# A change to a kernel

A Trainium2 kernel in raw Bass. Each change is traced through the code before it is run; then its result is given, and at the end why.

## The inputs

From the reference program:

~~~python
kernel_name = 'mk_recurrent_d1_jaxref_r8_5a8500'
~~~

The reference program's inputs, by name, type and shape:

~~~text
L0_attn_x: float32 [16, 512, 128]
L0_attn_time_maa_k: float32 [128]
L0_attn_time_maa_v: float32 [128]
L0_attn_time_maa_r: float32 [128]
L0_attn_time_decay: float32 [16]
L0_attn_time_faaaa: float32 [16]
L0_attn_Wr: float32 [128, 128]
L0_attn_br: float32 [128]
L0_attn_Wk: float32 [128, 128]
L0_attn_bk: float32 [128]
L0_attn_Wv: float32 [128, 128]
L0_attn_bv: float32 [128]
L0_attn_Wo: float32 [128, 128]
L0_attn_bo: float32 [128]
L0_ffn_gate_W: float32 [8, 128]
L0_ffn_w1_e: float32 [8, 128, 512]
L0_ffn_w3_e: float32 [8, 128, 512]
L0_ffn_w2_e: float32 [8, 512, 128]
L0_ffn_w1_s: float32 [8, 128, 64]
L0_ffn_w3_s: float32 [8, 128, 64]
L0_ffn_w2_s: float32 [8, 64, 128]
~~~

## The kernel

This version passes the check below. Parts that the changes do not touch are left out, as marked.

~~~python
from contextlib import ExitStack
import numpy as np
import concourse.bass as bass
from concourse import mybir
F32, F16, I32 = mybir.dt.float32, mybir.dt.float16, mybir.dt.int32
ALU = mybir.AluOpType
ACT = mybir.ActivationFunctionType
AX = mybir.AxisListType.X
P = 128
HEADS, HD = 16, 8
Q = 32
CH = P // Q
HPG = Q // HD
SEQ = 512
TPS = SEQ // P
EXPERTS, WIDTH = 8, 512
FC = WIDTH // P
EW = 3 * WIDTH
UNIT = 256
XS = SEQ + 2
SW = 2.0 ** 8
SA = 2.0 ** 8
SS = 2.0 ** 4
SY = 2.0 ** 6
CONST = {}
def constants(routed):
# ... lines 27 to 46 left out
    for name, a in parts.items():
        a = np.asarray(a, np.float32)
        CONST[name] = (at, a.shape[1])
        at += a.shape[1]
        out.append(a)
    return np.concatenate(out, 1)
def build(nc, nb, x, decay, per_head, maa, wT, bias, bias_rows, gateT, w1e, w3e, w2e, w1s, w3s, w2s, const, out):
    NTOK = nb * SEQ
    NT = NTOK // P
    SHARED = NTOK // UNIT
    ROUTED = 2 * NTOK // UNIT + EXPERTS - 1
    NU = SHARED + ROUTED
    NG = nb // 4
    NA = TPS * NG
    TPU = UNIT // P
    NTHR = NTOK // UNIT
    rows_in = nc.dram_tensor("sorted_rows", (ROUTED * UNIT, P), F32, kind="Internal").ap()
    rows_out = nc.dram_tensor("sorted_results", (ROUTED * UNIT, P), F32, kind="Internal").ap()
    ctx = ExitStack()
    with ctx:
        def sb(name, shape, dt=F32):
            return ctx.enter_context(nc.sbuf_tensor(name, shape, dt))
        def carve(*regions):
            left = [[r, 0] for r in regions]
            def take(shape, dt=F32):
                n = int(np.prod(shape[1:]))
                words = n if dt != F16 else n // 2
                for r in left:
                    if r[1] + words <= r[0].shape[1]:
                        v = r[0][:, r[1]:r[1] + words]
                        r[1] += words
                        break
                else:
                    raise ValueError("no room")
                if dt != F32:
                    v = v.bitcast(dt)
                names = "abc"[:len(shape) - 1]
                if len(names) > 1:
                    v = v.rearrange(f"p ({' '.join(names)}) -> p {' '.join(names)}", **dict(zip(names, shape[1:])))
                return v
            return take
        sems, waited = {}, {}
        def sem(name):
            if name not in sems:
                sems[name] = ctx.enter_context(nc.semaphore(name))
            return sems[name]
        def done(instruction, name, n=1):
            instruction.then_inc(sem(name), n)
        def wait(eng, name, n):
            key = (str(eng.engine), name)
            if n > waited.get(key, 0):
                waited[key] = n
                eng.wait_ge(sem(name), n)
        cst = sb("cst", [P, const.shape[1]])
        def C(name):
            at, n = CONST[name]
            return cst[:, at:at + n]
# ... lines 104 to 109 left out
        stage = sb("stage", [P, 2, EW])
        ffn = sb("ffn", [P, NT, P])
        before = sb("before", [P, P], F16)
        ones16 = sb("ones16", [P, P], F16)
# ... lines 114 to 121 left out
        psum = [ctx.enter_context(nc.psum_tensor(f"bank{i}", [P, 512], F32)) for i in range(8)]
        NXB = 3
# ... lines 124 to 132 left out
        NYB = 3
        ybuf = sb("ybuf", [P, NYB, TPU, P])
        take = carve(ffn[:, NT // 2:, :].rearrange("p a b -> p (a b)"))
        lg = take([P, NT, EXPERTS])
        ta = take([P, NT, EXPERTS])
# ... lines 138 to 142 left out
        zsum = sb("zsum", [P, NT])
        gates = [sb(f"gates{k}", [P, NT]) for k in range(2)]
        incl = take([P, EXPERTS, NT])
        posn = take([P, NT, EXPERTS])
# ... lines 147 to 198 left out
        NUM = 3
# ... lines 200 to 207 left out
        yl = take([P, 2, 512], F16)
        picked = [take([P, 2, 4, P]) for k in range(2)]
        xin = take([P, 2, 4, P])
        mo = take([P, 2, 4, P])
        gt = take([P, 2, 512])
        res = take([P, 2, 512])
# ... lines 214 to 216 left out
        block = ctx.enter_context(nc.Block())
        pe, act, dve, pool, sp = {}, {}, {}, {}, {}
        V, A, T, G = nc.vector, nc.scalar, nc.tensor, nc.gpsimd
        def rep(ap, n):
            return ap.unsqueeze(2).to_broadcast([ap.shape[0], ap.shape[1], n])
        def rep_mid(ap, n):
            return ap.unsqueeze(1).to_broadcast([ap.shape[0], n, ap.shape[1]])
        def sp_start():
            for b in range(nb):
                done(nc.sync.dma_start(rows[:, b * TPS:(b + 1) * TPS, :], x_rows[b]), f"x_in{b}", 16)
                if b == 0:
                    done(nc.sync.dma_start(cst[:, :], const), "const_in", 16)
                    done(nc.sync.dma_start(gate32[:, :], gateT), "gate_in", 16)
                    for dst, src in ((dec, decay), (hdc, per_head), (mx, maa), (w32, wT), (brk, bias)):
                        done(nc.sync.dma_start(dst[:], src), "small_in", 16)
        def expert_of(k):
            return (k - 1) % (EXPERTS + 1)
        def sp_weights(k):
            s, e = k % 2, expert_of(k)
            if k >= 2:
                wait(nc.sync, "w_lo", k - 1)
            w1, w3, w2 = (w1s, w3s, w2s) if e == EXPERTS else (w1e[e], w3e[e], w2e[e])
            for i, w in enumerate((w1, w3, w2)):
                dst = stage[:, s, i * WIDTH:(i + 1) * WIDTH]
                if e == EXPERTS and i < 2:
                    w = w.rearrange("n d f -> d n f")
                    dst = dst.rearrange("p (n f) -> p n f", n=8)
                elif i == 2:
                    w = (w.rearrange("n f d -> (n f) d") if e == EXPERTS else w).rearrange("(c p) d -> p c d", p=P)
                    dst = dst.rearrange("p (c d) -> p c d", d=P)
                done(nc.sync.dma_start(dst, w), f"w_in{s}", 16)
        def sp_zero():
            wait(nc.sync, "zeros", 1)
            n = ROUTED * UNIT
            z = zero_rows
            flat = rows_in.rearrange("(p a) d -> p (a d)", p=P)
            width, at = flat.shape[1], 0
            while at < width:
                k = min(z.shape[1], width - at)
                done(nc.sync.dma_start(flat[:, at:at + k], z[:, 0:k]), "zeroed", 16)
                at += k
        zero_rows = ffn[:, 0:NT // 2, :].rearrange("p a b -> p (a b)")
        zero_dmas = -(-ROUTED * UNIT // (NT // 2 * P))
        def dve_prologue():
            done(V.memset(ffn[:, 0:NT // 2, :], 0.0), "zeros")
            wait(V, "const_in", 16)
            done(V.tensor_copy(before[:, :], C("before")), "tri")
            done(V.memset(ones16[:, :], 1.0), "tri")
            wait(V, "gate_in", 16)
            done(V.tensor_scalar(gate32[:, :], gate32[:, :], SW, None, ALU.mult), "gate_s")
            wait(V, "gate_s", 1)
            done(V.tensor_copy(gateh[:, :], gate32[:, :]), "gate_s")
            wait(V, "gate_s", 2)
            done(V.tensor_tensor(gatel[:, :], gate32[:, :], gateh[:, :], ALU.subtract), "gate_s")
        def pool_prologue():
            for t in (xh, xl):
                for b in range(nb):
                    done(G.memset(t[:, b * XS:b * XS + 2], 0.0), "zero_cols")
        def dve_stats(b):
            wait(V, f"x_in{b}", 16)
            for t in range(b * TPS, (b + 1) * TPS):
                done(V.bn_stats(stats[:, t, :], rows[:, t, :]), "bn")
            wait(V, "bn", (b + 1) * TPS)
            for t in range(b * TPS, (b + 1) * TPS):
                done(V.bn_aggr(mv[:, t, :], stats[:, t, :]), "mv")
            wait(V, "mv", (b + 1) * TPS)
            done(V.tensor_scalar(vare[:, b * TPS:(b + 1) * TPS], mv[:, b * TPS:(b + 1) * TPS, 1], 1e-5, None,
                                 ALU.add), "vare")
        def act_std(b):
            wait(A, "vare", b + 1)
            done(A.activation(std[:, b * TPS:(b + 1) * TPS], vare[:, b * TPS:(b + 1) * TPS], ACT.Sqrt), "std")
        def dve_norm(b):
            wait(V, "std", b + 1)
            done(V.reciprocal(rstd[:, b * TPS:(b + 1) * TPS], std[:, b * TPS:(b + 1) * TPS]), "rstd")
            wait(V, "rstd", b + 1)
            for t in range(b * TPS, (b + 1) * TPS):
                done(V.tensor_scalar(rows[:, t, :], rows[:, t, :], mv[:, t, 0:1], rstd[:, t:t + 1],
                                     ALU.subtract, ALU.mult), "normed")
        def pe_flip(b):
            wait(T, "const_in", 16)
            wait(T, "normed", (b + 1) * TPS)
            if b >= 4:
                wait(T, "x_lo", b - 3)
            for t in range(TPS):
                i = T.transpose(psum[b % 4][:, t * P:(t + 1) * P], rows[:, b * TPS + t, :], C("ident"))
            done(i, "flipped")
        def act_flip(b):
            wait(A, "flipped", b + 1)
            done(A.copy(xh[:, b * XS + 2:(b + 1) * XS], psum[b % 4][:, :]), "x_hi")
        def dve_flip(b):
            wait(V, "x_hi", b + 1)
            done(V.tensor_tensor(xl[:, b * XS + 2:(b + 1) * XS], psum[b % 4][:, :], xh[:, b * XS + 2:(b + 1) * XS],
                                 ALU.subtract), "x_lo")
        def pe_gate(b):
            wait(T, "gate_s", 3)
            wait(T, "x_lo", b + 1)
            for t in range(TPS):
                at = b * XS + 2 + t * P
                o = psum[7][:, (b * TPS + t) * EXPERTS:(b * TPS + t + 1) * EXPERTS]
                T.matmul(o, xh[:, at:at + P], gateh[:, :], start=True, stop=False)
                T.matmul(o, xh[:, at:at + P], gatel[:, :], start=False, stop=False)
                i = T.matmul(o, xl[:, at:at + P], gateh[:, :], start=False, stop=True)
            done(i, "logits")
        def act_split_w(k):
            s, e = k % 2, expert_of(k)
            wait(A, "w_scaled", k + 1)
            done(A.copy(wh[:, e * EW:(e + 1) * EW], stage[:, s, :]), "w_hi")
        def pool_split_w(k):
            s, e = k % 2, expert_of(k)
            wait(G, f"w_in{s}", 48 * (k // 2 + 1))
            done(G.tensor_scalar(stage[:, s, :], stage[:, s, :], SW, None, ALU.mult), "w_scaled")
            wait(G, "w_scaled", k + 1)
            wait(G, "w_hi", k + 1)
            done(G.tensor_tensor(wl[:, e * EW:(e + 1) * EW], stage[:, s, :], wh[:, e * EW:(e + 1) * EW],
                                 ALU.subtract), "w_lo")
        def dve_route():
            n = [0]
            def link(i):
                n[0] += 1
                done(i, "route")
                wait(V, "route", n[0])
# ... lines 338 to 341 left out
            for k in range(2):
                link(V.tensor_reduce(top[k][:, :], cur[:, :, :], AX, ALU.max))
                link(V.tensor_tensor(ta[:, :, :], cur[:, :, :], rep(top[k][:, :], EXPERTS), ALU.is_equal))
                link(V.tensor_tensor(ta[:, :, :], ta[:, :, :], rank, ALU.mult))
                link(V.tensor_reduce(tc_[:, :], ta[:, :, :], AX, ALU.max))
                link(V.tensor_tensor(oh[k][:, :, :], rep(tc_[:, :], EXPERTS), rank, ALU.is_equal))
                if k == 0:
                    link(V.scalar_tensor_tensor(tb[:, :, :], oh[0][:, :, :], -3e38, lg[:, :, :], ALU.mult, ALU.add))
                    cur = tb
            link(V.tensor_tensor(chosen[:, :, :], oh[0][:, :, :], oh[1][:, :, :], ALU.add))
            done(V.tensor_tensor(ta[:, :, :], lg[:, :, :], rep(top[0][:, :], EXPERTS), ALU.subtract), "shifted")
            done(V.tensor_tensor(tc_[:, :], top[1][:, :], top[0][:, :], ALU.subtract), "shifted")
            wait(V, "counts", 1)
            for e in range(EXPERTS):
                i = V.tensor_tensor_scan(
                    incl[:, e, :], C("ones").to_broadcast([P, NT]),
                    psum[1][:, 0:NT * EXPERTS].rearrange("p (t e) -> p e t", e=EXPERTS)[:, e, :],
                    0.0, ALU.mult, ALU.add)
                done(i, "scanned")
            wait(V, "scanned", EXPERTS)
            link(V.tensor_tensor(over[:, :, :], rep(incl[:, :, NT - 1], NTHR),
                                 rep_mid(C("units")[:, 0:NTHR], EXPERTS), ALU.is_gt))
            link(V.tensor_reduce(room[:, :], over[:, :, :], AX, ALU.add))
            link(V.tensor_scalar(room[:, :], room[:, :], float(UNIT), None, ALU.mult))
            link(V.tensor_tensor_scan(ends[:, :], C("ones").to_broadcast([P, EXPERTS]), room[:, :], 0.0,
                                      ALU.mult, ALU.add))
            link(V.tensor_tensor(begins[:, :], ends[:, :], room[:, :], ALU.subtract))
            link(V.tensor_tensor(eun[:, :, 1:EXPERTS], rep(C("units")[:, 0:ROUTED], EXPERTS - 1),
                                 rep_mid(begins[:, 1:EXPERTS], ROUTED), ALU.is_ge))
            link(V.tensor_reduce(eidf[:, :], eun[:, :, 1:EXPERTS], AX, ALU.add))
            done(V.tensor_copy(eid[:, :], eidf[:, :]), "unit_experts")
            tot = psum[1][:, 0:NT * EXPERTS].rearrange("p (t e) -> p t e", e=EXPERTS)
            cum = psum[0][:, 0:NT * EXPERTS].rearrange("p (t e) -> p t e", e=EXPERTS)
            link(V.tensor_tensor(posn[:, :, :], incl[:, :, :].rearrange("p e t -> p t e"), tot, ALU.subtract))
            link(V.tensor_tensor(posn[:, :, :], posn[:, :, :], cum, ALU.add))
            link(V.tensor_tensor(posn[:, :, :], posn[:, :, :], rep_mid(begins[:, :], NT), ALU.add))
            for k in range(2):
                link(V.tensor_tensor(tb[:, :, :], posn[:, :, :], oh[k][:, :, :], ALU.mult))
                link(V.tensor_reduce(posf[:, :], tb[:, :, :], AX, ALU.add))
                done(V.tensor_copy(pos[k][:, :], posf[:, :]), "places")
                wait(V, "places", k + 1)
            wait(V, "exps", 2)
            link(V.tensor_reduce(zsum[:, :], ta[:, :, :], AX, ALU.add))
            link(V.reciprocal(zsum[:, :], zsum[:, :]))
            done(V.tensor_scalar(gates[0][:, :], zsum[:, :], 0.5, None, ALU.mult), "gates")
            wait(V, "gates", 1)
            done(V.tensor_tensor(gates[1][:, :], tc_[:, :], gates[0][:, :], ALU.mult), "gates")
        def act_route():
            wait(A, "shifted", 2)
            done(A.activation(ta[:, :, :], ta[:, :, :], ACT.Exp, scale=1.0 / SW), "exps")
            done(A.activation(tc_[:, :], tc_[:, :], ACT.Exp, scale=1.0 / SW), "exps")
        ROUTE_CHOSEN = 1 + 5 * 2 + 1 + 1
        def pe_route():
            wait(T, "tri", 2)
            wait(T, "route", ROUTE_CHOSEN)
            m = chosen[:, :, :].rearrange("p t e -> p (t e)")
            T.matmul(psum[0][:, 0:NT * EXPERTS], before[:, :], m, start=True, stop=True)
            done(T.matmul(psum[1][:, 0:NT * EXPERTS], ones16[:, :], m, start=True, stop=True), "counts")
        def pool_scatter():
            wait(G, "places", 2)
            wait(G, "normed", NT)
            wait(G, "zeroed", 16 * zero_dmas)
            for t in range(NT):
                for k in range(2):
                    done(G.indirect_dma_start(rows_in, bass.IndirectOffsetOnAxis(pos[k][:, t:t + 1], 0),
                                              rows[:, t, :], None), "scattered", 16)
        def routed(v):
            return v >= SHARED
        def sp_sorted(v):
            r = v - SHARED
            wait(nc.sync, "scattered", 16 * 2 * NT)
            if r >= NXB:
                wait(nc.sync, "s_flipped", r - NXB + 1)
            done(nc.sync.dma_start(srows[:, r % NXB, :, :],
                                   rows_in[r * UNIT:(r + 1) * UNIT, :].rearrange("(t p) d -> p t d", p=P)),
                 f"s_in{r % NXB}", 16)
        def pe_sorted(v):
            r = v - SHARED
            wait(T, f"s_in{r % NXB}", 16 * (r // NXB + 1))
            if r == 0:
                wait(T, "route", ROUTE_CHOSEN)
            if r >= 2:
                wait(T, "s_lo", r - 1)
            for t in range(TPU):
                i = T.transpose(psum[6 + r % 2][:, t * P:(t + 1) * P], srows[:, r % NXB, t, :], C("ident"))
            done(i, "s_flipped")
        def act_sorted(v):
            r = v - SHARED
            wait(A, "s_flipped", r + 1)
            if r >= NXB:
                wait(A, "up", 2 * (v - NXB + 1))
            done(A.copy(sxh[:, r % NXB, :], psum[6 + r % 2][:, 0:UNIT]), "s_hi")
        def dve_sorted(v):
            r = v - SHARED
            wait(V, "s_hi", r + 1)
            done(V.tensor_tensor(sxl[:, r % NXB, :], psum[6 + r % 2][:, 0:UNIT], sxh[:, r % NXB, :],
                                 ALU.subtract), "s_lo")
        expert_at = {}
        def weights(v, part, c):
            at = part * WIDTH + c * P
            if not routed(v):
                at += EXPERTS * EW
                return wh[:, at:at + P], wl[:, at:at + P]
            d = bass.ds(expert_at[v] + at, P)
            return wh[:, d], wl[:, d]
        def pe_up(v, h):
# ... lines 448 to 451 left out
            if routed(v):
                if h == 0:
                    wait(T, "w_lo", EXPERTS + 1)
                    wait(T, "unit_experts", 1)
                    expert_at[v] = T.value_load(eid[0:1, v - SHARED:v - SHARED + 1], min_val=0,
                                                max_val=EXPERTS - 1) * EW
                r = v - SHARED
                wait(T, "s_lo", r + 1)
                mh, ml = sxh[:, r % NXB, :], sxl[:, r % NXB, :]
            else:
                at = v * UNIT // SEQ * XS + 2 + v * UNIT % SEQ
                mh, ml = xh[:, at:at + UNIT], xl[:, at:at + UNIT]
# ... lines 464 to 473 left out
        def act_up(v, h):
            i = 2 * v + h
            wait(A, "up", i + 1)
            if i == 0:
                wait(A, "aconst_ready", 1)
            if i >= 2:
                wait(A, "gated", i - 1)
            done(A.activation(sg[:, i % 2, :], psum[2 * (i % 2)][:, :], ACT.Silu, scale=1.0 / SW), "silu")
        def dve_up(v, h):
            i = 2 * v + h
            wait(V, "silu", i + 1)
            if i >= 2:
                wait(V, "gu_lo", i - 1)
            done(V.tensor_tensor(gu[:, i % 2, :], sg[:, i % 2, :], psum[2 * (i % 2) + 1][:, :], ALU.mult), "gated")
        def act_split(v, h):
            i = 2 * v + h
            wait(A, "gated", i + 1)
            if v >= 2:
                wait(A, "down", v - 1)
            done(A.copy(guh[:, v % 2, h * 2 * UNIT:(h + 1) * 2 * UNIT], gu[:, i % 2, :]), "gu_hi")
        def dve_split(v, h):
            i = 2 * v + h
            wait(V, "gu_hi", i + 1)
            s = slice(h * 2 * UNIT, (h + 1) * 2 * UNIT)
            done(V.tensor_tensor(gul[:, v % 2, s], gu[:, i % 2, :], guh[:, v % 2, s], ALU.subtract), "gu_lo")
        def pe_down(v):
            wait(T, "gu_lo", 2 * v + 2)
            if v >= 2:
                wait(T, "y_out", v - 1)
            for c in range(FC):
                a, b = weights(v, 2, c)
                for t in range(TPU):
                    o = psum[4 + v % 2][:, t * P:(t + 1) * P]
                    s = slice(c * UNIT + t * P, c * UNIT + (t + 1) * P)
                    T.matmul(o, guh[:, v % 2, s], a, start=(c == 0 and t == 0), stop=False)
                    T.matmul(o, guh[:, v % 2, s], b, start=False, stop=False)
                    k = T.matmul(o, gul[:, v % 2, s], a, start=False,
                                 stop=(c == FC - 1 and t == TPU - 1))
            done(k, "down")
        def act_down(v):
            wait(A, "down", v + 1)
            src = psum[4 + v % 2][:, 0:UNIT]
            if not routed(v):
                if v == 0:
                    wait(A, "zeroed", 16 * zero_dmas)
                done(A.mul(ffn[:, v * TPU:(v + 1) * TPU, :].rearrange("p t d -> p (t d)"), src,
                           0.5 / 8 / SW / SW), "y_out")
            else:
                r = v - SHARED
                if r >= NYB:
                    wait(A, f"y_stored{r % NYB}", 16 * (r // NYB))
                done(A.mul(ybuf[:, r % NYB, :, :].rearrange("p t d -> p (t d)"), src, 1.0 / SW / SW), "y_out")
        def sp_down(v):
            r = v - SHARED
            if r >= 0:
                wait(nc.sync, "y_out", v + 1)
                done(nc.sync.dma_start(rows_out[r * UNIT:(r + 1) * UNIT, :].rearrange("(t p) d -> p t d", p=P),
                                       ybuf[:, r % NYB, :, :]), f"y_stored{r % NYB}", 16)
        def act_aconst():
            wait(A, "small_in", 80)
            done(A.activation(rate[:, :], dec[:, :], ACT.Exp), "rates")
            done(A.activation(rates[:, :], hdc[:, 0:HEADS], ACT.Exp), "rates")
            wait(A, "rates", 5)
            done(A.activation(wmat[:, :, :], wtmp[:, :, :], ACT.Exp, scale=-1.0), "decays")
            done(A.activation(wk[:, :].rearrange("p (h n) -> p h n", n=HD), rep(rates[:, :], HD), ACT.Exp,
                              scale=C("to_end")), "decays")
            done(A.activation(wb0[:, :], C("step"), ACT.Exp, scale=nrate[:, :]), "decays")
            done(A.activation(ws[:, :], rate[:, :], ACT.Exp, scale=-float(Q)), "decays")
        def dve_aconst():
            n = [0]
            def link(i):
                n[0] += 1
                done(i, "aconst")
                wait(V, "aconst", n[0])
# ... lines 548 to 552 left out
            link(V.tensor_scalar(nrate[:, :], rate[:, :], -1.0, None, ALU.mult))
            done(V.tensor_tensor(wtmp[:, :, :], rep(rates[:, :], Q), rep_mid(C("gap"), HEADS), ALU.mult), "rates")
            wait(V, "decays", 4)
            link(V.tensor_tensor(wmat[:, :, :], wmat[:, :, :], rep_mid(C("later"), HEADS), ALU.mult))
            link(V.tensor_tensor(wtmp[:, :, :], rep(hdc[:, HEADS:2 * HEADS], Q), rep_mid(C("same"), HEADS), ALU.mult))
            link(V.tensor_tensor(wmat[:, :, :], wmat[:, :, :], wtmp[:, :, :], ALU.add))
            link(V.tensor_scalar(wb[:, :], wb0[:, :], SY / SS / SW, None, ALU.mult))
            link(V.tensor_scalar(omx[:, :], mx[:, :], -1.0, 1.0, ALU.mult, ALU.add))
            for i in range(3):
                link(V.tensor_scalar(ws32[:, i, :], w32[:, i, :], omx[:, i:i + 1], SW, ALU.mult, ALU.mult))
# ... lines 563 to 573 left out
            link(V.scalar_tensor_tensor(brw[0:2, :], brl[0:2, :], C("ident")[0:2, 1:2], bro[0:2, :],
                                        ALU.mult, ALU.add))
            link(V.tensor_copy(f2[:, :], C("first2")))
            done(V.tensor_copy(f2y[:, :], C("first2y")), "aconst_ready")
        def dve_state0():
            wait(V, "down", NU)
            done(V.memset(st[:, :, :, :], 0.0), "ready")
        def sp_bias():
            for i in range(2):
                done(nc.sync.dma_start(bro[i:i + 1, :], bias_rows), "bias_in", 16)
        def where(u):
            return u // NG, u % NG
        def cols(t, g, shift):
            def of(tt):
                v = t[:, 4 * g * XS:4 * (g + 1) * XS].rearrange("p (b s) -> p b s", s=XS)
                return v[:, :, 2 + tt * P - shift:2 + (tt + 1) * P - shift]
            return of
        KV, PR, PK, PO = (0, 1), 2, 3, 4
        proj_order = []
        def prow(u, k):
            return proj_order.index((u, k))
        def pe_proj(u, k):
            tt, g = where(u)
            n = prow(u, k)
            o = psum[n % 2]
            if n >= 2:
                wait(T, "proj_free", n - 1)
            if u == 0 and k == 0:
                wait(T, "ready", 1)
                wait(T, "zero_cols", 2 * nb)
                wait(T, "aconst_ready", 1)
            if k not in KV:
                i = 0
                for shift in range(2):
                    mh, ml = cols(xh, g, shift)(tt), cols(xl, g, shift)(tt)
                    wsl = 3 * shift + k - PR
                    for a, m in ((wph, mh), (wph, ml), (wpl, mh)):
                        j = T.matmul(o[:, :], a[:, wsl, :], m, start=(i == 0), stop=(i == 5))
                        i += 1
            else:
                for s in range(2):
                    b = 2 * k + s
# ... lines 616 to 618 left out
                    for shift in range(2):
                        ch, cl = cols(xh, g, shift)(tt)[:, b, :], cols(xl, g, shift)(tt)[:, b, :]
                        for a, m in ((ch, wph), (ch, wpl), (cl, wph)):
                            j = T.matmul(oo, a, m[:, 3 * shift + 1:3 * shift + 3, :].rearrange("p a d -> p (a d)"),
# ... lines 623 to 625 left out
        def act_proj(u, k):
# ... lines 627 to 632 left out
            if k in KV:
# ... lines 634 to 636 left out
                done(A.copy(kth[:, s, 2 * k:2 * k + 2, :], kt[:, k, :, :]), "kt_hi")
            else:
                i = k - PR
                done(A.activation((rh, kh)[i][:, s, :], o[:, :], ACT.Identity, bias=brs[:, i:i + 1]), "proj_hi")
        def dve_proj1(u, k):
            n = prow(u, k)
            if k in KV:
                wait(V, "proj", n + 1)
                if u >= 1:
                    wait(V, "kt_lo", 2 * u + k - 1)
                v3 = psum[n % 2][:, :].rearrange("p (s c) -> p s c", s=2)
                done(V.tensor_tensor(kt[:, k, :, :], v3[:, :, 0:P], rep_mid(wk[:, :], 2), ALU.mult), "kdec")
        def dve_proj2(u, k):
# ... lines 650 to 652 left out
            if k in KV:
# ... lines 654 to 658 left out
                done(V.tensor_tensor(ktl[:, s, b, :], kt[:, k, :, :], kth[:, s, b, :], ALU.subtract),
                     "kt_lo")
            else:
                i = k - PR
                hi, lo = ((rh, rl), (kh, kl))[i]
                done(V.scalar_tensor_tensor(lo[:, s, :], o[:, :], brs[:, i:i + 1], hi[:, s, :],
                                            ALU.add, ALU.subtract), "proj_free")
        def act_mask(u, half):
            s = u % 2
            src, dst = ((rh, rmh), (rl, rml))[half]
            wait(A, "proj_free", prow(u, PR) + 1)
            for q in range(HPG):
                done(A.mul(dst[:, s, q, :], src[:, s, :], C("slot")[:, q:q + 1]), "rmask")
        def of_step(j):
            return j // 4, j % 4, j // 4 % NG
        def last_step(j):
            u, c, _ = of_step(j)
            return j - 1 if c else 4 * (u - NG) + 3
        def version(j):
            u, c, _ = of_step(j)
            return (4 * where(u)[0] + c) % 2
        def pe_inter(j):
            u, c, g = of_step(j)
            if c == 0 and u >= 1:
                wait(T, "yint", u)
            wait(T, "state_lo", j + 1)
            wait(T, "proj_free", prow(u, PR) + 1)
            for b in range(4):
                o = psum[7][:, b * P + c * Q:b * P + (c + 1) * Q]
                S = slice(b * P, (b + 1) * P)
                R = slice(b * P + c * Q, b * P + (c + 1) * Q)
# ... lines 690 to 693 left out
        def pe_update(j):
            u, c, g = of_step(j)
            wait(T, "kt_lo", 2 * u + 2)
            if j >= 1:
                wait(T, "um", j)
            R = slice(c * Q, (c + 1) * Q)
            for b in range(4):
                o = psum[6][:, b * P:(b + 1) * P]
                T.matmul(o, kth[R, u % 2, b, :], vh[R, u % 2, b, :], start=True, stop=False)
                T.matmul(o, kth[R, u % 2, b, :], vl[R, u % 2, b, :], start=False, stop=False)
                k = T.matmul(o, ktl[R, u % 2, b, :], vh[R, u % 2, b, :], start=False, stop=True)
            done(k, "upd")
        def dve_update(j):
            wait(V, "upd", j + 1)
            if j >= NUM:
                wait(V, "state", j - NUM + 1)
            done(V.tensor_tensor(um[:, j % NUM, :].rearrange("p (b d) -> p b d", b=4),
                                 psum[6][:, :].rearrange("p (b d) -> p b d", b=4),
                                 rep_mid(C("head"), 4), ALU.mult), "um")
        def dve_state(j):
            u, c, g = of_step(j)
            wait(V, "um", j + 1)
            if last_step(j) >= 0:
                wait(V, "state", last_step(j) + 1)
                wait(V, "state_lo", last_step(j) + 1)
            a = version(j)
            done(V.scalar_tensor_tensor(st[:, g, 1 - a, :], st[:, g, a, :], ws[:, 0:1], um[:, j % NUM, :],
                                        ALU.mult, ALU.add), "state")
        def act_state(j):
            u, c, g = of_step(j)
            if last_step(j) >= 0:
                wait(A, "state", last_step(j) + 1)
            else:
                wait(A, "ready", 1)
            if j >= 2:
                wait(A, "inter", j - 1)
            done(A.copy(sh[:, j % 2, :], st[:, g, version(j), :]), "state_hi")
        def pool_state(j):
            u, c, g = of_step(j)
            wait(G, "state_hi", j + 1)
            done(G.tensor_tensor(sl[:, j % 2, :], st[:, g, version(j), :], sh[:, j % 2, :], ALU.subtract),
                 "state_lo")
        def pe_local_av(u, b):
            i, s = 4 * u + b, u % 2
            n, (vu, vb) = i - 1, divmod(i - 1, 4)
            vs = vu % 2
            for g in range(CH):
                if u < NA:
                    if g == 0:
                        wait(T, "rmask", 8 * (u + 1))
                        wait(T, "proj_free", prow(u, PK) + 1)
                        if i >= 2:
                            wait(T, "a_dec", i - 1)
                    R = slice(g * Q, (g + 1) * Q)
                    wait(T, "local", 4 * i + g)
                    for n3, (ka, ra) in enumerate(((kh, rmh), (kh, rml), (kl, rmh))):
                        for c in range(CH):
                            X = slice(b * P + c * Q, b * P + (c + 1) * Q)
                            k = T.matmul(psum[2 + i % 2][c * Q:(c + 1) * Q, g * P:(g + 1) * P],
                                         ka[R, s, X], ra[R, s, :, X], start=(n3 == 0), stop=(n3 == 2))
                    done(k, "local")
                if n >= 0:
                    c = g
                    if c == 0:
                        wait(T, "a_lo", n + 1)
                        if n >= 2:
                            wait(T, "ysel", 3 * (n - 1))
                    R = slice(c * Q, (c + 1) * Q)
                    wait(T, "av", 4 * n + c)
                    for n3, (va, aa) in enumerate(((vh, ah), (vl, ah), (vh, al))):
                        for m in range(CH):
                            M, N = slice(m * Q, (m + 1) * Q), slice(m * P, (m + 1) * P)
                            k = T.matmul(psum[4 + n % 2][M, c * P:(c + 1) * P],
                                         va[R, vs, vb, M], aa[R, n % 2, N], start=(n3 == 0), stop=(n3 == 2))
                    done(k, "av")
        def dve_local1(u, b):
            i = 4 * u + b
            wait(V, "local", 4 * (i + 1))
            if i >= 2:
                wait(V, "a_lo", i - 1)
            done(V.tensor_tensor(a32[:, i % 2, :], psum[2 + i % 2][:, :],
                                 wmat[:, :, :].rearrange("p h i -> p (h i)"), ALU.mult), "a_dec")
        def act_local(u, b):
            i = 4 * u + b
            wait(A, "a_dec", i + 1)
            if i >= 2:
                wait(A, "av", 4 * (i - 1))
            done(A.copy(ah[:, i % 2, :], a32[:, i % 2, :]), "a_hi")
        def dve_local2(u, b):
            i = 4 * u + b
            wait(V, "a_hi", i + 1)
            done(V.tensor_tensor(al[:, i % 2, :], a32[:, i % 2, :], ah[:, i % 2, :], ALU.subtract), "a_lo")
        def act_av(u, b):
            i = 4 * u + b
            wait(A, "av", 4 * (i + 1))
            if u >= 2:
                wait(A, "y32", u - 1)
            y4 = psum[4 + i % 2][:, :].rearrange("p (c q i) -> p c q i", c=CH, q=HPG)
            done(A.mul(yacc[:, u % 2, b, :].rearrange("p (c i) -> p c i", c=CH), y4[:, :, 0, :],
                       C("slot_y")[:, 0:1]), "ysel0")
        def dve_av(u, b):
            i = 4 * u + b
            wait(V, "ysel0", i + 1)
            y4 = psum[4 + i % 2][:, :].rearrange("p (c q i) -> p c q i", c=CH, q=HPG)
            acc = yacc[:, u % 2, b, :].rearrange("p (c i) -> p c i", c=CH)
            for q in range(1, HPG):
                m = C("slot_y")[:, q:q + 1]
                if q > 1:
                    wait(V, "ysel", 3 * i + q - 1)
                done(V.scalar_tensor_tensor(acc, y4[:, :, q, :], m, acc, ALU.mult, ALU.add), "ysel")
        def dve_join1(u):
            s = u % 2
            wait(V, "inter", 4 * (u + 1))
            done(V.tensor_tensor(yint[:, s, :].rearrange("p (a i) -> p a i", i=Q),
                                 psum[7][:, :].rearrange("p (a i) -> p a i", i=Q),
                                 rep_mid(wb[:, :], 16), ALU.mult), "yint")
        def dve_join2(u):
            s = u % 2
            wait(V, "yint", u + 1)
            wait(V, "ysel", 12 * (u + 1))
            if u >= 2:
                wait(V, "y_lo", u - 1)
            done(V.tensor_tensor(y32[:, s, :], yint[:, s, :], yacc[:, s, :, :].rearrange("p b d -> p (b d)"),
                                 ALU.add), "y32")
        def act_join(u):
            s = u % 2
            wait(A, "y32", u + 1)
            if u >= 2:
                wait(A, "proj", prow(u - 2, PO) + 1)
            done(A.copy(yh[:, s, :], y32[:, s, :]), "y_hi")
        def dve_join3(u):
            s = u % 2
            wait(V, "y_hi", u + 1)
            done(V.tensor_tensor(yl[:, s, :], y32[:, s, :], yh[:, s, :], ALU.subtract), "y_lo")
        def pe_out(u):
            s, n = u % 2, prow(u, PO)
            wait(T, "y_lo", u + 1)
            wait(T, "proj_free", n - 1)
            for b in range(4):
                o = psum[n % 2][:, b * P:(b + 1) * P]
                D = slice(b * P, (b + 1) * P)
                T.matmul(o, f2y[:, :], brw[:, 2 * P:3 * P], start=True, stop=False)
                T.matmul(o, yh[:, s, D], wph[:, 6, :], start=False, stop=False)
                T.matmul(o, yh[:, s, D], wpl[:, 6, :], start=False, stop=False)
                k = T.matmul(o, yl[:, s, D], wph[:, 6, :], start=False, stop=True)
            done(k, "proj")
        def tile(u, b):
            tt, g = where(u)
            return (4 * g + b) * TPS + tt
        def sp_fetch(u):
            tt, g = where(u)
            wait(nc.sync, "down", NU)
            if u >= 2:
                wait(nc.sync, "res", u - 1)
            done(nc.sync.dma_start(xin[:, u % 2, :, :], x_unit[g, tt]), f"x_again{u % 2}", 16)
        def pool_fetch(u, b):
            if u == 0 and b == 0:
                wait(G, "down", NU)
                for i in range(NYB):
                    wait(G, f"y_stored{i}", 16 * len(range(i, ROUTED, NYB)))
            if u >= 2:
                wait(G, "moe", 8 * (u - 1))
            t = tile(u, b)
            for k in range(2):
                done(G.indirect_dma_start(picked[k][:, u % 2, b, :], None, rows_out,
                                          bass.IndirectOffsetOnAxis(pos[k][:, t:t + 1], 0)),
                     f"picked{u % 2}", 16)
        def dve_moe(u):
            s = u % 2
            wait(V, f"picked{s}", 16 * 8 * (u // 2 + 1))
            wait(V, "y_out", SHARED)
            wait(V, "gates", 2)
            if u >= 2:
                wait(V, "moe_silu", u - 1)
            for k in range(2):
                for b in range(4):
                    t = tile(u, b)
                    src = ffn[:, t, :] if k == 0 else mo[:, s, b, :]
                    done(V.scalar_tensor_tensor(mo[:, s, b, :], picked[k][:, s, b, :], gates[k][:, t:t + 1], src,
                                                ALU.mult, ALU.add), "moe")
                if k == 0:
                    wait(V, "moe", 8 * u + 4)
        def act_moe(u):
            s = u % 2
            wait(A, "moe", 8 * (u + 1))
            if u >= 2:
                wait(A, "res", u - 1)
            done(A.activation(gt[:, s, :], mo[:, s, :, :].rearrange("p b d -> p (b d)"), ACT.Silu), "moe_silu")
        def dve_end(u):
            s, n = u % 2, prow(u, PO)
            wait(V, "proj", n + 1)
            wait(V, "moe_silu", u + 1)
            if u >= 2:
                wait(V, f"stored{s}", 16 * (u // 2))
            done(V.scalar_tensor_tensor(res[:, s, :], psum[n % 2][:, :], 1.0 / SY / SW, gt[:, s, :],
                                        ALU.mult, ALU.mult), "proj_free")
            wait(V, "proj_free", n + 1)
            wait(V, f"x_again{s}", 16 * (u // 2 + 1))
            done(V.tensor_tensor(res[:, s, :], res[:, s, :], xin[:, s, :, :].rearrange("p b d -> p (b d)"),
                                 ALU.add), "res")
        def sp_end(u):
            tt, g = where(u)
            wait(nc.sync, "res", u + 1)
            done(nc.sync.dma_start(out_unit[g, tt], res[:, u % 2, :].rearrange("p (b d) -> p b d", b=4)),
                 f"stored{u % 2}", 16)
        stages = {
            "start": dict(sp=sp_start, dve=dve_prologue, pool=pool_prologue),
            "bias": dict(sp=sp_bias),
            "weights_in": dict(sp=sp_weights),
            "zero": dict(sp=sp_zero),
            "stats": dict(dve=dve_stats, act=act_std),
            "norm": dict(dve=dve_norm),
            "flip": dict(pe=pe_flip, act=act_flip),
            "flip2": dict(dve=dve_flip),
            "gate": dict(pe=pe_gate),
            "split_w": dict(act=act_split_w, pool=pool_split_w),
            "route": dict(dve=dve_route, act=act_route, pe=pe_route, pool=pool_scatter),
            "aconst": dict(act=act_aconst, dve=dve_aconst),
            "sorted_in": dict(sp=sp_sorted),
            "sorted": dict(pe=pe_sorted, act=act_sorted, dve=dve_sorted),
            "up": dict(pe=pe_up, act=act_up, dve=dve_up),
            "split": dict(act=act_split, dve=dve_split),
            "down": dict(pe=pe_down, act=act_down, sp=sp_down),
            "state0": dict(dve=dve_state0),
            "proj": dict(pe=pe_proj, act=act_proj, dve=dve_proj1),
            "proj2": dict(dve=dve_proj2),
            "mask": dict(act=act_mask),
            "inter": dict(pe=pe_inter),
            "update": dict(pe=pe_update, dve=dve_update),
            "state": dict(dve=dve_state),
            "state_parts": dict(act=act_state, pool=pool_state),
            "products": dict(pe=pe_local_av),
            "local": dict(dve=dve_local1, act=act_local),
            "local2": dict(dve=dve_local2),
            "av": dict(act=act_av, dve=dve_av),
            "join_state": dict(dve=dve_join1),
            "join": dict(dve=dve_join2, act=act_join),
            "join2": dict(dve=dve_join3),
            "out": dict(pe=pe_out),
            "x_again": dict(sp=sp_fetch),
            "fetch": dict(pool=pool_fetch),
            "moe": dict(dve=dve_moe, act=act_moe),
            "end": dict(dve=dve_end, sp=sp_end),
        }
        plan = [("start",), ("bias",), ("weights_in", 0), ("weights_in", 1), ("zero",)]
        split = 0
        for b in range(nb + 2):
            if b < nb:
                plan.append(("stats", b))
            if 1 <= b <= nb:
                plan += [("norm", b - 1), ("flip", b - 1)]
            if b >= 2:
                plan += [("flip2", b - 2), ("gate", b - 2)]
            if (b >= nb // 2 or b >= 6) and split <= EXPERTS:
                plan.append(("split_w", split))
                if split + 2 <= EXPERTS:
                    plan.append(("weights_in", split + 2))
                split += 1
        for k in range(split, EXPERTS + 1):
            plan.append(("split_w", k))
            if k + 2 <= EXPERTS:
                plan.append(("weights_in", k + 2))
        plan.append(("route",))
        plan.append(("aconst",))
        for v in range(NU + 1):
            if v < NU:
                if routed(v):
                    for w in range(v + 2, v + 3) if v > SHARED else range(v, v + 3):
                        if w < NU:
                            plan.append(("sorted_in", w))
                    for w in range(v + 1, v + 2) if v > SHARED else range(v, v + 2):
                        if w < NU:
                            plan.append(("sorted", w))
                for h in range(2):
                    plan += [("up", v, h), ("split", v, h)]
            if v > 0:
                plan.append(("down", v - 1))
        def proj(u, k):
            proj_order.append((u, k))
            return ("proj", u, k)
        plan += [("state0",), ("x_again", 0)]
        for k in range(4):
            plan += [proj(0, k), ("proj2", 0, k)]
            if k == PR:
                plan += [("mask", 0, 0), ("mask", 0, 1)]
        plan += [("state_parts", 0), ("update", 0), ("update", 1)]
        plan += [("fetch", 0, b) for b in range(4)]
        NJ = 4 * NA
        for u in range(NA + 1):
            for i in range(4):
                j = 4 * u + i
                more = u + 1 < NA
                if u < NA:
                    plan += [("inter", j), ("state", j)]
                    if i == 3:
                        plan.append(("join_state", u))
                    if j + 1 < NJ:
                        plan.append(("state_parts", j + 1))
                    if more:
                        plan.append(proj(u + 1, i))
                    if j + 2 < NJ:
                        plan.append(("update", j + 2))
                    if more and i == 0:
                        plan.append(("x_again", u + 1))
                    if more:
                        plan.append(("fetch", u + 1, i))
                if u < NA or i == 0:
                    plan.append(("products", u, i))
                if u < NA:
                    plan.append(("local", u, i))
                if more:
                    plan.append(("proj2", u + 1, i))
                    if i >= PR:
                        plan.append(("mask", u + 1, i - PR))
                last = (u, i - 1) if i else (u - 1, 3)
                if 0 <= last[0] < NA:
                    plan.append(("av", *last))
                if u < NA:
                    plan.append(("local2", u, i))
                if i == 0 and u > 0:
                    plan += [("join", u - 1), ("moe", u - 1)]
                if i == 1 and u > 0:
                    plan.append(("join2", u - 1))
                    proj_order.append((u - 1, PO))
                    plan += [("out", u - 1), ("end", u - 1)]
        def run(kind):
            for name, *args in plan:
                if kind in stages[name]:
                    stages[name][kind](*args)
        @block.sync
        def _(e):
            run("sp")
            for s in range(2):
                e.wait_ge(sem(f"stored{s}"), 16 * len(range(s, NA, 2)))
        @block.gpsimd
        def _(e):
            run("pool")
        @block.scalar
        def _(e):
            run("act")
        @block.vector
        def _(e):
            run("dve")
        @block.tensor
        def _(e):
            run("pe")
def kernel(**inputs):
    import concourse.bacc as bacc
    from concourse.bass_utils import run_bass_kernel_spmd
    a = {k[3:]: np.asarray(v) for k, v in inputs.items()}
    x = np.ascontiguousarray(a["attn_x"])
    nb = x.shape[0]
    arrays = {
        "x": x,
        "decay": np.repeat(a["attn_time_decay"], HD)[:, None],
        "per_head": np.broadcast_to(np.concatenate([a["attn_time_decay"], a["attn_time_faaaa"]]), (P, 2 * HEADS)),
        "maa": np.stack([a["attn_time_maa_r"], a["attn_time_maa_k"], a["attn_time_maa_v"]], 1),
        "wT": np.stack([a["attn_Wr"].T, a["attn_Wk"].T, a["attn_Wv"].T, a["attn_Wo"].T], 1),
        "bias": np.stack([a["attn_br"], a["attn_bk"]], 1),
        "bias_rows": np.concatenate([a["attn_bk"], a["attn_bv"], a["attn_bo"]])[None, :],
        "gateT": a["ffn_gate_W"].T,
        "w1e": a["ffn_w1_e"], "w3e": a["ffn_w3_e"], "w2e": a["ffn_w2_e"],
        "w1s": a["ffn_w1_s"], "w3s": a["ffn_w3_s"], "w2s": a["ffn_w2_s"],
        "const": constants(2 * nb * SEQ // UNIT + EXPERTS - 1),
    }
    arrays = {k: np.ascontiguousarray(v) for k, v in arrays.items()}
    nc = bacc.Bacc("TRN2", target_bir_lowering=False, num_devices=1)
    aps = {k: nc.dram_tensor(k, v.shape, mybir.dt.from_np(v.dtype), kind="ExternalInput").ap()
           for k, v in arrays.items()}
    out = nc.dram_tensor("out", x.shape, F32, kind="ExternalOutput").ap()
    build(nc, nb, *[aps[k] for k in arrays], out)
    return run_bass_kernel_spmd(nc, [arrays], core_ids=[0]).results[0]["out"]
~~~

## The check

Each version is built for the chip and then run in the instruction-level simulator with its race detector on. The run must end, and the outputs must be finite and agree with the reference within bounds. A version can fail by a data race, a semaphore race, a deadlock, NaN or inf, wrong values, a read of memory that it has not written, or a refusal by the build. The simulator fills memory that was never written with NaN and refuses most reads of bytes that still belong to an earlier tile.

## Change 1, to the kernel above

~~~diff
--- before.py
+++ after.py
@@ -852,30 +852,32 @@
                 for i in range(NYB):
                     wait(G, f"y_stored{i}", 16 * len(range(i, ROUTED, NYB)))
             if u >= 2:
-                wait(G, "moe", 8 * (u - 1))
+                wait(G, "moe", 4 * (u - 1))
             t = tile(u, b)
             for k in range(2):
                 done(G.indirect_dma_start(picked[k][:, u % 2, b, :], None, rows_out,
                                           bass.IndirectOffsetOnAxis(pos[k][:, t:t + 1], 0)),
                      f"picked{u % 2}", 16)
-        def dve_moe(u):
+        def pool_moe(u):
             s = u % 2
-            wait(V, f"picked{s}", 16 * 8 * (u // 2 + 1))
-            wait(V, "y_out", SHARED)
-            wait(V, "gates", 2)
-            if u >= 2:
-                wait(V, "moe_silu", u - 1)
+            tt, g = where(u)
+            wait(G, f"picked{s}", 16 * 8 * (u // 2 + 1))
+            wait(G, "y_out", SHARED)
+            wait(G, "gates", 2)
+            of = lambda a: a[:, 4 * g * TPS:4 * (g + 1) * TPS]
+            share = of(ffn).rearrange("p (b t) d -> p b t d", t=TPS)[:, :, tt, :]
             for k in range(2):
-                for b in range(4):
-                    t = tile(u, b)
-                    src = ffn[:, t, :] if k == 0 else mo[:, s, b, :]
-                    done(V.scalar_tensor_tensor(mo[:, s, b, :], picked[k][:, s, b, :], gates[k][:, t:t + 1], src,
-                                                ALU.mult, ALU.add), "moe")
-                if k == 0:
-                    wait(V, "moe", 8 * u + 4)
+                gate = of(gates[k]).rearrange("p (b t) -> p b t", t=TPS)[:, :, tt]
+                if k == 1 and u >= 2:
+                    wait(G, "moe_silu", u - 1)
+                done(G.tensor_tensor(picked[k][:, s, :, :], picked[k][:, s, :, :], rep(gate, P), ALU.mult), "moe")
+            wait(G, "moe", 4 * u + 1)
+            done(G.tensor_tensor(mo[:, s, :, :], picked[0][:, s, :, :], share, ALU.add), "moe")
+            wait(G, "moe", 4 * u + 3)
+            done(G.tensor_tensor(mo[:, s, :, :], mo[:, s, :, :], picked[1][:, s, :, :], ALU.add), "moe")
         def act_moe(u):
             s = u % 2
-            wait(A, "moe", 8 * (u + 1))
+            wait(A, "moe", 4 * (u + 1))
             if u >= 2:
                 wait(A, "res", u - 1)
             done(A.activation(gt[:, s, :], mo[:, s, :, :].rearrange("p b d -> p (b d)"), ACT.Silu), "moe_silu")
@@ -932,7 +934,7 @@
             "out": dict(pe=pe_out),
             "x_again": dict(sp=sp_fetch),
             "fetch": dict(pool=pool_fetch),
-            "moe": dict(dve=dve_moe, act=act_moe),
+            "moe": dict(pool=pool_moe, act=act_moe),
             "end": dict(dve=dve_end, sp=sp_end),
         }
         plan = [("start",), ("bias",), ("weights_in", 0), ("weights_in", 1), ("zero",)]
@@ -997,6 +999,9 @@
                         plan.append(("x_again", u + 1))
                     if more:
                         plan.append(("fetch", u + 1, i))
+                if i == 2 and u > 0:
+                    proj_order.append((u - 1, PO))
+                    plan += [("out", u - 1), ("end", u - 1)]
                 if u < NA or i == 0:
                     plan.append(("products", u, i))
                 if u < NA:
@@ -1011,11 +1016,9 @@
                 if u < NA:
                     plan.append(("local2", u, i))
                 if i == 0 and u > 0:
-                    plan += [("join", u - 1), ("moe", u - 1)]
+                    plan.append(("join", u - 1))
                 if i == 1 and u > 0:
-                    plan.append(("join2", u - 1))
-                    proj_order.append((u - 1, PO))
-                    plan += [("out", u - 1), ("end", u - 1)]
+                    plan += [("join2", u - 1), ("moe", u - 1)]
         def run(kind):
             for name, *args in plan:
                 if kind in stages[name]:
~~~

### Trace

1. The hunks, in the diff's order.
 - `pool_fetch`: the threshold on semaphore `moe` goes from `8 * (u - 1)` to `4 * (u - 1)`.
 - `dve_moe` becomes `pool_moe`: four GpSimd `tensor_tensor` instructions per unit on `picked`, `gates`, `ffn` and `mo`. Each adds 1 to `moe`, so a unit gives 4. The waits on `picked`, `y_out`, `gates` and `moe_silu` move to the Pool queue.
 - `act_moe`: the `moe` threshold goes from 8 to 4 per unit.
 - `stages`: `moe` now has a Pool part and an ACT part.
 - The plan: `out` and `end` of unit u-1, with their `proj_order` entry, move to i == 2, ahead of `products`. `moe` moves from the end of i == 0 to the end of i == 1, beside `join2`.

2. The count per unit. `pool_moe(u)` issues two multiplies in the loop over k, then two adds, each with `done(..., "moe")`: 4. After unit 0 the value is 4, after unit 1 it is 8. `act_moe` waits for `4 * (u + 1)`, which is all of unit u. The internal waits are `4 * u + 1` (first multiply) before the first add and `4 * u + 3` (both multiplies and the first add) before the second. The thresholds agree with the increments.

3. New operands. `of(ffn)` takes 16 consecutive tiles on dim 1. The rearrangement to `p b t d` with TPS = 4 and index `tt` gives [128, 4, 128], tiles `(4 * g + b) * 4 + tt`, the same as `tile(u, b)`. `gate` is [128, 4], and `rep(gate, P)` gives [128, 4, 128] with a zero last step. All operands of `pool_moe` are SBUF: `picked` and `mo` are from `take`, `ffn` and `gates` from `sb`. The Trainium skill's GPSIMD page rules out PSUM for this engine, and no PSUM operand appears. No illegal operand shows.

4. The Pool queue order, by hand. `run("pool")` emits stages in plan order, and Pool runs one stream. NA = TPS * NG = 4 * (nb // 4), so NA is at least 4 and `more` holds for u = 0, 1 and 2 at least in `u + 1 < NA`, with u = 2 being the last at NA = 4.
 - Before the loop: `state_parts 0`, then `fetch(0, 0..3)`, no `moe` wait as u < 2.
 - Loop u = 0: `fetch(1, i)` for i = 0..3, again without a `moe` wait. No `moe` stage is planned, since the entry needs u > 0.
 - Loop u = 1, i = 0: `state_parts 5`, then `fetch(2, 0)`, whose u is 2, so `wait(G, "moe", 4 * (u - 1))` asks for `moe` >= 4.
 - Loop u = 1, i = 1: `state_parts 6`, `fetch(2, 1)`, and only at the end of that pass `moe(0)`.

5. Question: can `moe` reach 4 before `fetch(2, 0)` waits? The increments of `moe` are now all in `pool_moe`; the DVE function is gone and `act_moe` increments `moe_silu`. The first `pool_moe` call is `moe(0)`, placed in the Pool stream after `fetch(2, 0)`. At the wait the semaphore is 0 and its only source is later in the same stream. `wait` emits `eng.wait_ge`, since the recorded value for Pool on `moe` is still 0 and 4 is greater. Pool stops there for ever. In the old version `moe(0)` ran on DVE, a separate stream, so the same Pool wait could be met. This finding holds on every schedule.

6. What the stall reaches. `pool_state(6)` sits after the stuck wait, so `state_lo` stays at 6 (j = 0..5). `pe_inter(6)`, at u = 1, i = 2, waits for `state_lo` >= 7 and stops PE. ACT reaches `act_moe(0)`, which waits for `moe` >= 4, and stops too. The SP stream ends with waits for `stored0` and `stored1`, which need `res` from `dve_end`. The kernel cannot end.

7. The moved `out` and `end`, checked on their own. Rows: `proj(0, 0..3)` are 0 to 3, `proj(1, 0..3)` are 4 to 7, then in u = 1 `proj(2, 0)` = 8, `proj(2, 1)` = 9, `proj(2, 2)` = 10, PO of unit 0 = 11, and `proj(2, 3)` = 12. In the plan for i == 2, `end(0)` comes before `proj2(2, 2)`, which follows `products` and `local`. Question: what is `proj_free` when DVE runs `dve_end(0)`?

8. In `dve_proj2` the branch for PR increments `proj_free` on DVE, and the KV branch has unseen lines. The printed use `wait(T, "proj_free", n - 1)` before reusing a bank two rows later fits one increment per row. On that count, rows 0 to 9 give 10, and `dve_end(0)` adds its own for 11. It then issues `wait(V, "proj_free", n + 1)` with n = 11, so 12. The missing one is row 10, whose PR increment is in `proj2(2, 2)`, later on the same DVE stream. DVE would also wait for itself. This rests partly on the left-out KV lines, but step 5 does not.

9. Banks for the moved rows. Row 10 uses bank 0 and row 11 uses bank 1. `pe_out` waits for `proj_free` >= 10, that is rows 0 to 9, which includes row 9 in bank 1. The reuse of bank 1 by row 11 is ordered by that wait; the moved position of `out` alone brings no PSUM conflict.

10. Data hazards of `pool_moe`. The `picked` half s is overwritten by `fetch(u, b)`, guarded by `moe` >= 4 * (u - 1), which is all of unit u-2's reads. `mo` of unit u-2 is read by `act_moe`, and the write in unit u follows `moe_silu` >= u - 1, waited for ahead of the k = 1 multiply and so ahead of both adds. Those accesses would be ordered, but no `pool_moe` is ever reached.

11. Could a race show before the stall? Up to `fetch(2, 0)` no changed memory access has executed on Pool: `fetch(0, ·)` and `fetch(1, ·)` are unaltered, and `pool_moe` lies beyond. On PE, `out(0)` is in i == 2, after `inter(6)`, which is stuck. So `dve_end(0)` is not fed either, and no changed data access precedes the stall.

12. Weighing. The first and certain fault is the Pool stream waiting at `fetch(2, 0)` for `moe` >= 4, when only the later `moe(0)` on that stream can supply it. The second, independent of it, is `dve_end(0)` waiting for `proj_free` 12 ahead of `proj2(2, 2)`. Both are self-waits in program order, and the first shows as a hang. The forecast is a deadlock.

Verdict before the run: it deadlocks (chance of passing: 2 in 100).

### Result

The version deadlocked.

~~~text
DeadlockException: Deadlock detected!
simulate(): machine quiescent with 42 timeline(s) still parked — deadlock:
  core 0 I-24661: parked on SemWait { wait: SyncWait { sync_type: semaphore, id: 146, ant_name: Some("state_lo"), wait_mode: sem_ge_imm, wait_value: Some(7), wait_reg: None }, receive_overhead_ns: 29 }
  core 0 I-24679
~~~

## Trying a fix

Step 5 found it: Pool parks at `fetch(2, 0)` on `moe` >= 4, so `pool_state(6)` never supplies the message's `state_lo` 7 for `pe_inter(6)`. Step 8's `proj_free` self-wait is mended too. Fetches must follow `moe(u - 1)`; `end` must follow `proj2(u + 1, 2)`.

~~~diff
--- before.py
+++ after.py
@@ -998,9 +998,9 @@
                     if more and i == 0:
                         plan.append(("x_again", u + 1))
-                    if more:
-                        plan.append(("fetch", u + 1, i))
+                    if more and i >= 2:
+                        plan += [("fetch", u + 1, b) for b in (2 * i - 4, 2 * i - 3)]
                 if i == 2 and u > 0:
                     proj_order.append((u - 1, PO))
-                    plan += [("out", u - 1), ("end", u - 1)]
+                    plan.append(("out", u - 1))
                 if u < NA or i == 0:
                     plan.append(("products", u, i))
@@ -1020,4 +1020,6 @@
                 if i == 1 and u > 0:
                     plan += [("join2", u - 1), ("moe", u - 1)]
+                if i == 2 and u > 0:
+                    plan.append(("end", u - 1))
         def run(kind):
             for name, *args in plan:
~~~

All four fetches of unit u+1 now follow `moe(u - 1)` on Pool, so `moe` can reach 4 * u before they wait. `end(u - 1)` follows `proj2(u + 1, 2)`, so `proj_free` counts rows 10, 11, 12 in order. The DMA count per unit stays 8. The remaining risks are the first real run of the `pool_moe` operands and the left-out projection lines, which likely free one row each. A pass is likely. Chance of passing: 86 in 100.

The patched version passed the check.

The pass confirms that the patched plan ends with right values, `pool_moe` included; it was not run on a chip. The patch cures the fault: `fetch(2, 0)` now follows `moe(0)` on Pool. It gives up starting the fetches at i = 0, two now falling in each of i = 2 and 3. Planning `moe` ahead of `fetch` at i = 0 would be another place; that was not run. `out` keeps its new position and only `end` moves later; the mend of the fetches and the mend of `end` were not run apart.

## Why change 1 failed

The rule comes from the code: a stream cannot pass a wait that only its own later instruction meets. Before the change `fetch(2, 0)` also stood ahead of `moe(0)` in the plan, and that was safe because `dve_moe` raised `moe` on another stream.

The same rule covers `proj_free` on DVE: `end` must follow the `proj2` of every row numbered before it. Before the change it did, since `end` stood behind `proj2` in pass i = 1.

A chip would hang too (not run); the Trainium skill's page on hangs names unsatisfiable semaphore waits as a cause.

The trace in hindsight. Step 5 decided it, and step 6 named the very wait that the message prints. Both hold.

The second fault, in steps 7 and 8, is not shown by the message. That count rested partly on left-out lines of `dve_proj2`, as step 8 said. The patched version mends both faults together, so its pass does not show that `end` alone would have hung.

The failing run left steps 9 and 10 untested, because neither `out(0)` nor any `pool_moe` ran. In the patched version both run, with `out` still ahead of `products`, and the pass agrees with those steps: no PSUM conflict and no race on `picked` or `mo` was reported.

To carry over. When work that raises a semaphore moves to another engine, list that engine's existing waits on the same semaphore and check in plan order that each comes after those of the moved instructions whose increments it needs. Prefetches issued a unit ahead are the ones to trace first.
